# A change to a kernel

A Trainium2 kernel in raw Bass. Each change is traced through the code before it is run; then its result is given, and at the end why.

## The inputs

From the reference program:

~~~python
kernel_name = 'mk_gnn_ffn_d2_gnn_r8_9b8248'
~~~

The reference program's inputs, by name, type and shape:

~~~text
x: float32 [6250, 256]
src: int32 [100000]
dst: int32 [100000]
edge_attr_128: float32 [100000, 128]
L0_gnn_W: float32 [256, 8, 32]
L0_gnn_att_src: float32 [8, 32]
L0_gnn_att_dst: float32 [8, 32]
L0_gnn_bias: float32 [256]
L0_ffn_gamma: float32 [256]
L0_ffn_beta: float32 [256]
L0_ffn_Wr: float32 [256, 8]
L0_ffn_br: float32 [8]
L0_ffn_W1: float32 [8, 256, 512]
L0_ffn_b1: float32 [8, 512]
L0_ffn_W2: float32 [8, 512, 256]
L0_ffn_b2: float32 [8, 256]
L1_gnn_W_edge: float32 [128, 256]
L1_gnn_b_edge: float32 [256]
L1_gnn_W1: float32 [256, 256]
L1_gnn_b1: float32 [256]
L1_gnn_W2: float32 [256, 256]
L1_gnn_b2: float32 [256]
L1_gnn_eps: float32 []
L1_gnn_gamma: float32 [256]
L1_gnn_beta: float32 [256]
L1_ffn_router_w1: float32 [256, 128]
L1_ffn_router_b1: float32 [128]
L1_ffn_router_w2: float32 [128, 6]
L1_ffn_router_b2: float32 [6]
L1_ffn_expert_w1: float32 [6, 256, 256]
L1_ffn_expert_b1: float32 [6, 256]
L1_ffn_expert_w2: float32 [6, 256, 256]
L1_ffn_expert_b2: float32 [6, 256]
L1_ffn_expert_w3: float32 [6, 256, 256]
L1_ffn_expert_b3: float32 [6, 256]
~~~

## The kernel

This version passes the check below. Parts that the changes do not touch are left out, as marked.

~~~python
import concourse.bass as bass
from concourse import mybir
from contextlib import ExitStack
fp32 = mybir.dt.float32
bf16 = mybir.dt.bfloat16
i32 = mybir.dt.int32
u32 = mybir.dt.uint32
ALU = mybir.AluOpType
ACT = mybir.ActivationFunctionType
AX = mybir.AxisListType
P = 128
N = 6250
# ... lines 13 to 74 left out
    before = eng.snap(further + body)
# ... lines 76 to 598 left out
        def _(pe):
            def body(b):
                for j in range(CB):
                    c = b * CB + j
                    pe.wait_ge(ends_ready, 2 * c + 2)
                    for r in range(2):
                        ins = nc.tensor.matmul(ps_e[:, r * P:(r + 1) * P], ends[:, r, :], mem.ident[:, :], start=True, stop=True)
                    ins.then_inc(ends_turned, 1)
                    with pe.Fori(0, NT) as t:
                        pe.wait_ge(inside_ready, c * NT + t + 1)
                        nc.tensor.matmul(ps_n[:, 0:HEADS], inside[:, :], tile_at(mem.a_node, t)[:, 0:HEADS],
                                         start=True, stop=True).then_inc(found, 1)
                    pe.wait_ge(spread_ready, c + 1)
                    for h in range(HEADS):
                        ins = nc.tensor.matmul(ps[:, h * P:(h + 1) * P], spread[:, h, :], mem.ident[:, :], start=True, stop=True)
                    ins.then_inc(turned, 1)
            general(pe, body)
def phase_attention(nc, mem, acc):
    LEAD = 3
    with ExitStack() as ctx:
        sb = lambda n, s, d=fp32: ctx.enter_context(nc.sbuf_tensor(f"at_{n}", s, d))
        sem = lambda n: new_semaphore(nc, mem, ctx, f"at_{n}")
        msg = mem.room[:, :].rearrange("p (s c f) -> p s c f", s=SLOTS, c=SC)
        member = [sb(f"member{k}", [P, CB, P]) for k in range(3)]
        member_t = sb("member_t", [P, RING_T * EB], bf16)
        dst_row = sb("dst_row", [P, 2, EB])
        zeros = sb("zeros", [P, CB * PT], bf16)
        resets = sb("resets", [P, 2, 2, P])
        chain_reset = sb("chain_reset", [1, 2, 2 * P])
        of_dst = sb("of_dst", [P, 2, SC, 2 * HEADS])
        score, shift, above = sb("score", [P, HEADS, SC]), sb("shift", [P, HEADS, SC]), sb("above", [P, HEADS, SC])
        run_f, run_b, run_to, run_max = (sb(n, [P, P]) for n in ("run_f", "run_b", "run_to", "run_max"))
        carry_row, carry_col = sb("carry_row", [1, 2, HEADS, SC]), sb("carry_col", [P, 2])
        bound = sb("bound", [1, 2, HEADS])
        early, fall, scale, scale_1 = (sb(n, [1, HEADS]) for n in ("early", "fall", "scale", "scale_1"))
        ps_a = ctx.enter_context(nc.psum_tensor("at_ps", [P, 3, 512], fp32))
        ps_s = ctx.enter_context(nc.psum_tensor("at_pss", [P, 2, 512], fp32))
        ps_t = ctx.enter_context(nc.psum_tensor("at_pst", [P, 512], fp32))
        ps_c = ctx.enter_context(nc.psum_tensor("at_psc", [P, 512], fp32))
        ps_r = ctx.enter_context(nc.psum_tensor("at_psr", [P, 512], fp32))
        made, marked, spread, taken = sem("made"), sem("marked"), sem("spread"), sem("taken")
        scored, turned, scanned, crossed = sem("scored"), sem("turned"), sem("scanned"), sem("crossed")
        chained, carried, carry_in, turned_back = sem("chained"), sem("carried"), sem("carry_in"), sem("turned_back")
        shifted, weighted, msg_done = sem("shifted"), sem("weighted"), sem("msg_done")
        scale_in, scale_ready, scale_spread, rescaled = sem("scale_in"), sem("scale_ready"), sem("scale_spread"), sem("rescaled")
        first_ready, first_read, first_summed, first_out = \
            sem("first_ready"), sem("first_read"), sem("first_summed"), sem("first_out")
        more_ready, more_read, more_summed, more_out = sem("more_ready"), sem("more_read"), sem("more_summed"), sem("more_out")
        slot_read = sem("slot_read")
        landed = [gather_semaphore(nc, mem, "at_landed" + str(s)) for s in range(SLOTS)]
        reset_in = [sem(f"reset_in{s}") for s in range(2)]
        chain_in = [sem(f"chain_in{s}") for s in range(2)]
        dst_in = [sem(f"dst_in{s}") for s in range(2)]
        CHAINED = 6
        turn = ps_t[:, 0:P]
        turn_back = ps_t[:, P:2 * P]
        cross = [ps_c[0:1, w * VW:w * VW + P] for w in range(2)]
        edge_of = [ps_c[0:1, w * VW + P:(w + 1) * VW] for w in range(2)]
        block = ctx.enter_context(nc.Block())
        def heads_first(tile, h0):
            return tile[:, :, h0:h0 + HEADS].rearrange("p c h -> p h c")
        def weight_col(s):
            return msg[:, s, :, :].rearrange("p c (h w) -> p h c w", w=HW)[:, :, :, HD]
        def steps(eng, do):
            rounds = (NS - LEAD - 1) // SLOTS
            with eng.Fori(0, rounds) as i:
                for s in range(SLOTS):
                    do(SLOTS * i + s, s, i)
            for k in range(rounds * SLOTS, NS):
                do(k, k % SLOTS, k // SLOTS)
        def later(n, k, s, i):
            return k + n, (s + n) % SLOTS, i + (s + n) // SLOTS
        def has(n, k):
            return not isinstance(k, int) or k + n < NS
        def pair_slot(q):
            return (q & (RING_T - 1)) * EB
        def use_of(s, i):
            return 2 * i + s // 2 + 1
        @block.sync
        def _(sp):
            for k in range(NS):
                if k == 1:
                    sp.wait_ge(taken, 1)
                elif k >= 2:
                    sp.wait_ge(scored, 2 * k - 2)
                for b in (2 * k, 2 * k + 1):
                    sp.dma_start(dst_row[:, b % 2, :], mem.dst_flat[b * EB:(b + 1) * EB].partition_broadcast(P)).then_inc(dst_in[b % 2], 16)
                if k >= 2:
                    sp.wait_ge(scanned, 4 * k - 4)
                for w in range(2):
                    at = k * SC * P + w
                    for h in range(HEADS):
                        sp.dma_start(resets[h * SC:(h + 1) * SC, k % 2, w, :],
                                     mem.reset_flat[at:at + SC * P].rearrange("(c e) -> c e", e=P)).then_inc(reset_in[k % 2], 16)
                sp.dma_start(chain_reset[:, k % 2, :], mem.chain_flat[k, :].unsqueeze(0)).then_inc(chain_in[k % 2], 16)
        @block.gpsimd
        def _(pool):
            for k in range(NS):
                s = k % SLOTS
                if k >= SLOTS:
                    pool.wait_ge(slot_read, k - SLOTS + 1)
                for j in range(SC):
                    c = k * SC + j
                    pool.indirect_dma_start(msg[:, s, j, :], None, mem.h_table[:, :],
                                            bass.IndirectOffsetOnAxis(ap=mem.src_idx[:, c:c + 1].bitcast(u32), axis=0))\
                        .then_inc(landed[s], 16)
        @block.vector
        def _(dve):
            dve.sem_inc(spread, RING_T)
            dve.sem_inc(first_read, 2)
            dve.sem_inc(more_read, 1)
            nc.vector.memset(zeros[:, :], 0.0).then_inc(made, 1)
            nc.vector.memset(bound[:, :, :], -BIG).then_inc(made, 1)
            dve.wait_ge(made, 2)
            def mark(dst, b, t):
                return nc.vector.scalar_tensor_tensor(dst[:, :, :], mem.iota_row[:, :].unsqueeze(1).to_broadcast([P, CB, P]),
                                                      col(mem.neg_base, t),
                                                      cols(mem.dst_e, b * CB, CB).unsqueeze(2).to_broadcast([P, CB, P]),
                                                      op0=ALU.subtract, op1=ALU.is_equal)
            def mark_t(k, s, i):
                for p in range(2):
                    b = 2 * k + p
                    first, count, before = pairs_loop(dve, mem, b)
                    with dve.Fori(0, count) as r:
                        q, t = before + r, tile_of(first, r)
                        dve.wait_ge(dst_in[p], 16 * k + 16)
                        dve.wait_ge(spread, q + 1)
                        nc.vector.tensor_scalar(member_t[:, bass.ds(pair_slot(q), EB)], dst_row[:, p, :],
                                                col(mem.node_id, t), None, ALU.is_equal).then_inc(marked, 1)
            def take_spread(k, s):
                for p in range(2):
                    ins = nc.vector.tensor_reduce(of_dst[:, s % 2, p * CB:(p + 1) * CB, :],
                                                  ps_s[:, p, 0:CB * PT].rearrange("p (c k h) -> p c h k", c=CB, k=PARTS),
                                                  AX.X, ALU.add)
                ins.then_inc(taken, 1)
            def scores(k, s, i):
                dve.wait_ge(landed[s], 16 * SC * (i + 1))
                dve.wait_ge(taken, k + 1)
                if not isinstance(k, int) or k > 0:
                    dve.wait_ge(shifted, 2 * k)
                nc.vector.tensor_tensor(score[:, :, :], weight_col(s), heads_first(of_dst[:, s % 2, :, :], 0), ALU.add)\
                    .then_inc(scored, 1)
                dve.wait_ge(scored, 2 * k + 1)
                nc.vector.scalar_tensor_tensor(score[:, :, :], score[:, :, :], NEG_SLOPE, score[:, :, :],
                                               op0=ALU.mult, op1=ALU.max).then_inc(scored, 1)
            def scan_chunks(k, s, i):
                dve.wait_ge(turned, k + 1)
                dve.wait_ge(reset_in[s % 2], 32 * HEADS * use_of(s, i))
                nc.vector.tensor_tensor_scan(run_f[:, :], resets[:, s % 2, 0, :], turn, -BIG, ALU.add, ALU.max).then_inc(scanned, 1)
                nc.vector.tensor_tensor_scan(run_b[:, ::-1], resets[:, s % 2, 1, ::-1], turn[:, ::-1], -BIG,
                                             ALU.add, ALU.max).then_inc(scanned, 1)
            def scan_step(k, s, i):
                dve.wait_ge(crossed, k + 1)
                dve.wait_ge(chain_in[s % 2], 16 * use_of(s, i))
                nc.vector.tensor_tensor_scan(carry_row[:, 0, :, :].rearrange("p h c -> p (h c)"), chain_reset[:, s % 2, 0:P],
                                             cross[0], -BIG, ALU.add, ALU.max).then_inc(chained, 1)
                nc.vector.tensor_tensor_scan(carry_row[:, 1, :, :].rearrange("p h c -> p (h c)")[:, ::-1],
                                             chain_reset[:, s % 2, P:2 * P], cross[1], -BIG, ALU.add, ALU.max).then_inc(chained, 1)
            def flag(k, w):
                return mem.flags[0:1, k, w:w + 1] if isinstance(k, int) else \
                    mem.flags[0:1, bass.ds(k, 1), w:w + 1].rearrange("o k w -> o (k w)")
            def carry_over(k, s, i):
                dve.wait_ge(chained, CHAINED * k + 2)
                nc.vector.scalar_tensor_tensor(early[:, :], carry_row[:, 1, :, 0], flag(k, 1), edge_of[1],
                                               op0=ALU.add, op1=ALU.max).then_inc(chained, 1)
                dve.wait_ge(chained, CHAINED * k + 3)
                nc.vector.tensor_tensor(fall[:, :], bound[:, 0, :], early[:, :], ALU.subtract).then_inc(chained, 1)
                dve.wait_ge(chained, CHAINED * k + 4)
                nc.vector.tensor_scalar(fall[:, :], fall[:, :], 0.0, flag(k, 2), ALU.min, ALU.mult).then_inc(chained, 1)
                nc.vector.scalar_tensor_tensor(bound[:, 0, :], carry_row[:, 0, :, SC - 1], flag(k, 0), edge_of[0],
                                               op0=ALU.add, op1=ALU.max).then_inc(chained, 1)
            def scan_edges(k, s, i):
                dve.wait_ge(carry_in, k + 1)
                nc.vector.tensor_tensor_scan(run_to[:, :], resets[:, s % 2, 0, :], turn, carry_col[:, 0:1],
                                             ALU.add, ALU.max).then_inc(scanned, 1)
                dve.wait_ge(scanned, 4 * k + 3)
                nc.vector.tensor_tensor_scan(run_max[:, ::-1], resets[:, s % 2, 1, ::-1], run_to[:, ::-1], carry_col[:, 1:2],
                                             ALU.add, ALU.max).then_inc(scanned, 1)
            def shift_scores(k, s, i):
                dve.wait_ge(turned_back, k + 1)
                nc.vector.tensor_tensor(above[:, :, :], turn_back.rearrange("p (h c) -> p h c", c=SC),
                                        heads_first(of_dst[:, s % 2, :, :], HEADS), ALU.max).then_inc(shifted, 1)
                dve.wait_ge(shifted, 2 * k + 1)
                nc.vector.tensor_tensor(shift[:, :, :], score[:, :, :], above[:, :, :], ALU.subtract).then_inc(shifted, 1)
            def scale_less_one(k):
                dve.wait_ge(scale_in, k + 1)
                nc.vector.tensor_scalar(scale_1[:, :], scale[:, :], 1.0, None, ALU.subtract).then_inc(scale_ready, 1)
            def mark_first(k, p):
                b = 2 * k + p
                pairs = body_pairs(dve, mem, b)
                dve.wait_ge(first_read, b + 1)
                mark(member[p], b, pairs[0]).then_inc(first_ready, 1)
                return pairs
            def weigh(k, s, quarter):
                dve.wait_ge(weighted, k + 1)
                part = msg[:, s, quarter * HC:(quarter + 1) * HC, :].rearrange("p c (h w) -> p (c h) w", w=HW)
                nc.vector.tensor_tensor(part[:, :, 0:HD], part[:, :, 0:HD],
                                        part[:, :, HD:HW].to_broadcast([P, HC * HEADS, HD]), ALU.mult).then_inc(msg_done, 1)
            def rescale(k, pairs):
                first, _, _, further = pairs
                dve.wait_ge(scale_spread, k + 1)
                dve.wait_ge(first_out, 2 * k + 2)
                dve.wait_ge(more_out, further + 1)
                of_tile = tile_at(acc, first).rearrange("p (h w) -> p h w", w=HW)
                nc.vector.scalar_tensor_tensor(of_tile, ps_r[:, 0:HEADS].unsqueeze(2).to_broadcast([P, HEADS, HW]), 1.0, of_tile,
                                               op0=ALU.add, op1=ALU.mult).then_inc(rescaled, 1)
            def mark_further(k, p, pairs):
                first, count, _, further = pairs
                with dve.If(count > 1):
                    with dve.Fori(1, count) as r:
                        dve.wait_ge(more_read, further + r)
                        mark(member[2], 2 * k + p, tile_of(first, r)).then_inc(more_ready, 1)
            for k in range(2):
                mark_t(k, k, 0)
                _, count, before = pairs_loop(dve, mem, 2 * k + 1)
                dve.wait_ge(spread, before + count + RING_T)
                take_spread(k, k)
            scores(0, 0, 0)
            mark_t(2, 2, 0)
            scan_chunks(0, 0, 0)
            scan_step(0, 0, 0)
            carry_over(0, 0, 0)
# ... lines 821 to 830 stand in the diff
                    scan_chunks(*nxt)
                if has(2, k):
                    take_spread(k + 2, (s + 2) % SLOTS)
                pairs1 = mark_first(k, 1)
                weigh(k, s, 1)
                if has(1, k):
                    scan_step(*nxt)
                    carry_over(*nxt)
                rescale(k, pairs0)
                weigh(k, s, 2)
                if has(1, k):
                    scan_edges(*nxt)
                weigh(k, s, 3)
                if has(1, k):
                    shift_scores(*nxt)
# ... lines 846 to 851 stand in the diff
        @block.tensor
        def _(pe):
            pe.wait_ge(made, 2)
            def spread_scores(k, s, i, free=None):
                for p in range(2):
                    b = 2 * k + p
                    if p == 0:
                        pe.wait_ge(taken, k)
                    ins = nc.tensor.matmul(ps_s[:, p, 0:CB * PT], zeros[:, 0:P], zeros[:, :],
                                           start=True, stop=False, skip_group_check=True)
                    if p == 0 and free is not None:
                        ins.then_inc(free, 1)
                    first, count, before = pairs_loop(pe, mem, b)
                    with pe.Fori(0, count) as r:
                        q, t = before + r, tile_of(first, r)
                        pe.wait_ge(marked, q + 1)
                        for j in range(CB):
                            ins = nc.tensor.matmul(ps_s[:, p, j * PT:(j + 1) * PT], member_t[:, bass.ds(pair_slot(q) + j * P, P)],
                                                   tile_at(mem.parts, t), start=False, stop=True, skip_group_check=True)
                        ins.then_inc(spread, 1)
            def turn_scores(k):
                pe.wait_ge(scored, 2 * k + 2)
                nc.tensor.transpose(turn, score[:, :, :].rearrange("p h c -> p (h c)"), mem.ident[:, :]).then_inc(turned, 1)
            def cross_chunks(k):
                pe.wait_ge(scanned, 4 * k + 2)
                nc.tensor.matmul(ps_c[0:1, 0:VW], run_f[:, P - 1:P], mem.perm[:, 0, :], start=True, stop=False, skip_group_check=True)
                nc.tensor.matmul(ps_c[0:1, VW:2 * VW], run_b[:, 0:1], mem.perm[:, 1, :], start=True, stop=False, skip_group_check=True)
                heads = ps_c[0:1, 0:2 * VW].rearrange("p (w v) -> p w v", v=VW)[:, :, 0:P]\
                    .rearrange("p w (h c) -> p w h c", c=SC)[:, :, :, 0]
                nc.tensor.matmul(heads, mem.ones[0:1, 0:1], bound[:, :, :], start=False, stop=True, skip_group_check=True)\
                    .then_inc(crossed, 1)
            def carry_columns(k):
                pe.wait_ge(chained, CHAINED * k + 2)
                for w in range(2):
                    ins = nc.tensor.matmul(ps_t[:, 2 * P + w:2 * P + w + 1], carry_row[:, w, :, :].rearrange("p h c -> p (h c)"),
                                           mem.ones[0:1, 0:1], start=True, stop=True)
                ins.then_inc(carried, 1)
            def turn_max(k):
                pe.wait_ge(scanned, 4 * k + 4)
                nc.tensor.transpose(turn_back, run_max[:, :], mem.ident[:, :]).then_inc(turned_back, 1)
            def spread_scale(k):
                pe.wait_ge(scale_ready, k + 1)
                pe.wait_ge(first_ready, 2 * k + 1)
                nc.tensor.matmul(ps_r[:, 0:HEADS], member[0][0:1, 0, :], scale_1[:, :], start=True, stop=True).then_inc(scale_spread, 1)
            def products(which, k, s, p, half):
                for j in range(half * HC, (half + 1) * HC):
                    c = p * CB + j
                    ins = nc.tensor.matmul(ps_a[:, which, 0:MSG], member[which][:, j, :], msg[:, s, c, :], start=(j == 0), stop=False)
                return ins
            def first_half(k, s, p, half):
                if half == 0:
                    pe.wait_ge(first_ready, 2 * k + p + 1)
                    pe.wait_ge(first_out, 2 * k + p + 1)
                pe.wait_ge(msg_done, 4 * k + 2 * p + half + 1)
                ins = products(p, k, s, p, half)
                if half == 1:
                    ins.then_inc(first_read, 1)
            def add_so_far(which, t):
                return nc.tensor.matmul(ps_a[:, which, 0:MSG], mem.ident[:, :], tile_at(acc, t), start=False, stop=True)
            def further_tiles(k, s, p, pairs):
                first, count, _, further = pairs
                with pe.If(count > 1):
                    with pe.Fori(1, count) as r:
                        pe.wait_ge(more_ready, further + r)
                        pe.wait_ge(more_out, further + r)
                        products(2, k, s, p, 0)
                        products(2, k, s, p, 1).then_inc(more_read, 1)
                        pe.wait_ge(first_out, 2 * k + 4)
                        add_so_far(2, tile_of(first, r)).then_inc(more_summed, 1)
            spread_scores(0, 0, 0)
            spread_scores(1, 1, 0)
            turn_scores(0)
            spread_scores(2, 2, 0)
# ... lines 925 to 933 stand in the diff
                first_half(k, s, 0, 0)
                if has(1, k):
                    cross_chunks(k + 1)
                first_half(k, s, 0, 1)
                if has(1, k):
                    carry_columns(k + 1)
                pe.wait_ge(rescaled, k + 1)
                add_so_far(0, pairs0[0]).then_inc(first_summed, 1)
                first_half(k, s, 1, 0)
                if has(1, k):
                    turn_max(k + 1)
                first_half(k, s, 1, 1)
                pe.wait_ge(first_out, 2 * k + 3)
# ... lines 947 to 952 stand in the diff
        @block.scalar
        def _(act):
            act.sem_inc(first_out, 2)
            act.sem_inc(more_out, 1)
            def take_carry(k):
                act.wait_ge(carried, k + 1)
                nc.scalar.activation(carry_col[:, :], ps_t[:, 2 * P:2 * P + 2], ACT.Copy).then_inc(carry_in, 1)
            def scale_of(k):
                act.wait_ge(chained, CHAINED * k + 5)
                nc.scalar.activation(scale[:, :], fall[:, :], ACT.Exp).then_inc(scale_in, 1)
            def weights(k, s):
                act.wait_ge(shifted, 2 * k + 2)
                nc.scalar.activation(weight_col(s), shift[:, :, :], ACT.Exp).then_inc(weighted, 1)
            def copy_first(k, p, t):
                act.wait_ge(first_summed, 2 * k + p + 1)
                nc.scalar.activation(tile_at(acc, t), ps_a[:, p, 0:MSG], ACT.Copy).then_inc(first_out, 1)
            def copy_further(k, pairs):
                first, count, _, further = pairs
                with act.If(count > 1):
                    with act.Fori(1, count) as r:
                        act.wait_ge(more_summed, further + r)
                        nc.scalar.activation(tile_at(acc, tile_of(first, r)), ps_a[:, 2, 0:MSG], ACT.Copy).then_inc(more_out, 1)
            take_carry(0)
            scale_of(0)
            weights(0, 0)
            def body(k, s, i):
                pairs0 = body_pairs(act, mem, 2 * k)
                pairs1 = body_pairs(act, mem, 2 * k + 1)
                if has(1, k):
                    take_carry(k + 1)
                    scale_of(k + 1)
                copy_first(k, 0, pairs0[0])
                if has(1, k):
                    weights(k + 1, (s + 1) % SLOTS)
                copy_first(k, 1, pairs1[0])
                copy_further(k, pairs0)
                copy_further(k, pairs1)
            steps(act, body)
def phase_normalize(nc, mem, name, src, dst, bias_ap=None, table=None):
    UN = 7
    with ExitStack() as ctx:
        sb = lambda n, s: ctx.enter_context(nc.sbuf_tensor(f"{name}_{n}", s, fp32))
        sem = lambda n: new_semaphore(nc, mem, ctx, f"{name}_{n}")
        done = sem("done")
        if table is not None:
            bias = sb("bias", [P, D])
            bias_in, stored = sem("bias_in"), sem("stored")
        block = ctx.enter_context(nc.Block())
        if table is not None:
            @block.sync
            def _(sp):
                sp.dma_start(bias[:, :], bias_ap.partition_broadcast(P)).then_inc(bias_in, 16)
                for t in range(0, NT, UN):
                    sp.wait_ge(done, NT + t + UN)
                    sp.dma_start(table[t * P:(t + UN) * P, :].rearrange("(t p) f -> p t f", p=P),
                                 dst[:, t:t + UN, 0:D]).then_inc(stored, 16)
                sp.wait_ge(stored, 16 * (NT // UN))
        @block.vector
        def _(dve):
            with dve.Fori(0, NT // UN) as i:
                for j in range(UN):
                    t = i * UN + j
                    nc.vector.tensor_scalar(tile_at(dst, t, D), tile_at(src, t), col(mem.mean, t), col(mem.rstd, t),
                                            ALU.subtract, ALU.mult).then_inc(done, 1)
            dve.wait_ge(done, NT)
            if table is not None:
                dve.wait_ge(bias_in, 16)
                with dve.Fori(0, NT // UN) as i:
                    for j in range(UN):
                        t = i * UN + j
                        nc.vector.tensor_tensor(tile_at(dst, t, D), tile_at(dst, t, D), bias[:, :], ALU.add).then_inc(done, 1)
                dve.wait_ge(done, 2 * NT)
class Moe:
    pass
def phase_route(nc, mem, a, m, src):
    NE, BUFS = m.experts, 3
    with ExitStack() as ctx:
        sb = lambda n, s, d=fp32: ctx.enter_context(nc.sbuf_tensor(f"{m.name}r_{n}", s, d))
        pb = lambda n, s: ctx.enter_context(nc.psum_tensor(f"{m.name}r_{n}", s, fp32))
        sem = lambda n: new_semaphore(nc, mem, ctx, f"{m.name}r_{n}")
# ... lines 1033 to 1045 left out
        before = sb("before", [P, P])
# ... lines 1047 to 1566 left out
def phase_edge_messages(nc, mem, a, acc):
    RING = 4
    with ExitStack() as ctx:
# ... lines 1570 to 1583 left out
        first_ready, more_ready = sem("first_ready"), sem("more_ready")
# ... lines 1585 to 1626 left out
        def _(dve):
# ... lines 1628 to 1635 left out
            def mark_first(b, s):
                first, _, _ = pairs_loop(dve, mem, b)
                mark(member[s % 2], b, first).then_inc(first_ready, 1)
# ... lines 1639 to 1651 left out
            mark(member[0], 0, first).then_inc(first_ready, 1)
# ... lines 1653 to 1666 left out
        def _(pe):
# ... lines 1668 to 1702 left out
            def body(b, s, i):
# ... lines 1704 to 1708 left out
                pe.wait_ge(first_ready, b + 1)
# ... lines 1710 to 1965 left out
~~~

## The check

Each version is built for the chip and then run in the instruction-level simulator with its race detector on. The run must end, and the outputs must be finite and agree with the reference within bounds. A version can fail by a data race, a semaphore race, a deadlock, NaN or inf, wrong values, a read of memory that it has not written, or a refusal by the build. The simulator fills memory that was never written with NaN and refuses most reads of bytes that still belong to an earlier tile. The race detector takes semaphore waits and drains, with what follows from them, as order. Queue order serves between TensorE's matmuls and transposes, except in the row-tile case below; on another engine it does not order a compute instruction's write after an earlier compute instruction's read, whatever the distance. It also counts as data races, when nothing orders them, two engines on one PSUM bank and 32-partition quadrant, reads included; two matmuls from different row tiles of one tiling mode into one bank and quadrant; and two Pool instructions in which different Q7 cores both read or both write the same 16 partitions, the cores being counted from each operand's start partition. A wait on an engine's compute instruction covers its earlier compute instructions. Most reads of SBUF or PSUM bytes last written under another tensor's name are refused, padding included.

## Change 1, to the kernel above

~~~diff
--- before.py
+++ after.py
@@ -821,10 +821,9 @@
             scan_edges(0, 0, 0)
             shift_scores(0, 0, 0)
             scale_less_one(0)
+            scores(1, 1, 0)
             def body(k, s, i):
                 nxt = later(1, k, s, i)
-                if has(1, k):
-                    scores(*nxt)
                 pairs0 = mark_first(k, 0)
                 weigh(k, s, 0)
                 if has(1, k):
@@ -846,6 +845,8 @@
                     scale_less_one(k + 1)
                 mark_further(k, 0, pairs0)
                 mark_further(k, 1, pairs1)
+                if has(2, k):
+                    scores(*later(2, k, s, i))
                 if has(LEAD, k):
                     mark_t(*later(LEAD, k, s, i))
             steps(dve, body)
@@ -925,9 +926,8 @@
             cross_chunks(0)
             carry_columns(0)
             turn_max(0)
+            turn_scores(1)
             def body(k, s, i):
-                if has(1, k):
-                    turn_scores(k + 1)
                 pairs0 = body_pairs(pe, mem, 2 * k)
                 pairs1 = body_pairs(pe, mem, 2 * k + 1)
                 spread_scale(k)
@@ -947,6 +947,8 @@
                 add_so_far(1, pairs1[0]).then_inc(first_summed, 1)
                 further_tiles(k, s, 0, pairs0)
                 further_tiles(k, s, 1, pairs1)
+                if has(2, k):
+                    turn_scores(k + 2)
                 if has(LEAD, k):
                     spread_scores(*later(LEAD, k, s, i), slot_read)
             steps(pe, body)
~~~

### Trace

1. The diff, in order.
 - DVE prologue: adds `scores(1, 1, 0)` after `scale_less_one(0)` (`score`, `scored`).
 - DVE body head: drops `scores(*nxt)`.
 - DVE body tail: adds `scores(*later(2, k, s, i))` before `mark_t(*later(LEAD, ...))`.
 - PE prologue: adds `turn_scores(1)` after `turn_max(0)` (`turn` in `ps_t`, `turned`).
 - PE body head: drops `turn_scores(k + 1)`.
 - PE body tail: adds `turn_scores(k + 2)` before `spread_scores(*later(LEAD, ...), slot_read)`.

2. Is `score`, a single buffer, overwritten too early? `scores(m)` waits `shifted >= 2*m`. The prologue call has m=1 and needs 2, which `shift_scores(0)` supplies. The tail of body 0 has m=2 and needs 4, which `shift_scores(1)` supplies earlier in that body. The transpose of the old `score` is covered by the `turned` wait in `scan_chunks`. This closes, on the last trips also: `has(2, k)` stops at k+2 = NS-1, so every m is still made once.

3. Is `turn` overwritten early? `turn_scores(k+2)` waits `scored >= 2k+6`, the second instruction of `scores(k+2)`. DVE issues that after `scan_edges(k+1)`, the last reader of `turn`, and after `shift_scores(k+1)`, the reader of `turn_back`. The ScalarE read of `ps_t` is covered by `carry_in`. At k=0 the value 6 comes at DVE's tail. Closed.

4. Can the tails wait on each other? DVE's `mark_further` needs `more_read`, from PE's `further_tiles`, which precede `turn_scores`. `scores(2)` needs `taken` 3, from `take_spread(2)` in DVE body 0. `spread_scores(3)` needs `taken` 3 and `marked`, from `mark_t(3)` right after `scores(2)`. No cycle shows.

5. What else did the moved `scored` order? SP reads it: `sp.wait_ge(scored, 2 * k - 2)`, and then overwrites both halves of `dst_row` for step k. `mark_t(k-1)` reads those halves. Values by hand:
 - k=2 needs 2: `scores(0)`, issued after `mark_t(1)`. Covered.
 - k=3 needs 4: `scores(1)`, now late in the prologue, after `mark_t(2)`. Covered.
 - k=4 needs 6: `scores(2)`. In the old order it opened body 1, after `mark_t(3)` of body 0. Now it stands in body 0 directly before `mark_t(3)`.

 So `mark_t(3)` reads `dst_row[:, p, :]` for batches 6 and 7 while SP is free to load batches 8 and 9 over them. The earlier SP wait, `scanned >= 8` at k=3, is met by `scan_edges(1)`, earlier still. Nothing orders the load after the reads, and SP never waits on `dst_in`, so the loads for steps 3 and 4 are unordered too. `mark_t(3)` waits `dst_in[p] >= 64`, which increments of the step-4 load could help fill. The Trainium skill's DMA page warns of two transfers in flight sharing a semaphore.

6. What did the moved `turned` order? `take_spread` has no printed wait of its own. In a body it follows `scan_chunks(*nxt)`, which waits `turned >= k+2`.
 - Old order: `turn_scores(k+1)` opened PE body k, after `spread_scores(k+2)` at the tail of body k-1, so that wait covered the spread matmuls.
 - New order, body 0: `turn_scores(1)` follows `spread_scores(2)` in the prologue, so `take_spread(2)` is covered.
 - New order, body 1: `scan_chunks(2)` needs `turned` 3, from `turn_scores(2)` at the tail of PE body 0, before `spread_scores(3, ...)`.

 Could another wait cover `take_spread(3)`? `mark_first(1, 0)` needs `first_read` 3, the initial 2 plus one from body 0's first half. `weigh(1, 1, 0)` needs `weighted` 2. In `mark_t(3)`, `spread >= q + 1` starts with credit `RING_T` and covers only older pairs. None reaches the last matmul of `spread_scores(3)`.

7. Result of step 6: DVE may reduce `ps_s[:, p, 0:CB * PT]` for step 3 while PE still writes that bank. The PSUM page of the Trainium skill counts a TensorE write beside a VectorE read in one bank and quadrant as a collision. Partial sums could also be taken as finished.

8. Weighing. Two orderings vanish around the tail of body 0 and the head of body 1: SP's load over `dst_row`, and DVE's read of `ps_s`. Both are missing edges on every schedule. The shared `dst_in` count is a consequence that shows only as the increments land; wrong values would come later. The forecast is a data race, on `dst_row` or on the `ps_s` banks.

Verdict before the run: it fails with a data race (chance of passing: 3 in 100).

### Result

The version failed with a data race.

~~~text
RaceCondition: Single-core race (core 0)
WRITE(at_dst_row) without proper synchronization with prior op READ(at_dst_row) which is DVE instruction #248, but this WRITE is only synchronized with DVE instructions through #247. The current op is SDMA packets on HWDGE queue of SP (qSPDynamicHW) engines 0,1,2,3,4,5,6,7,8,9,10,11,12,13,14,15 (#104 on engine 0).
Prior Instruction I-6175 : DVE TensorScalarPtr out=[dt.bfloat16@at_member_t_set:R[DVE_tmp_6173][[4096, 128], [1, 1024]]] in=[dt.float32@at_dst_row_set:[[2048, 128], [1, 1024]], dt.float32@node_id_set:R[DVE_tmp_6182][[49, 128], [1, 1]]] op0=AluOpType.is_equal reverse0=False op1=AluOpType.bypass reverse1=False apply_transpose=False is_tensor_scalar_addr=False is_scalar_tensor_tensor=False is_tensor_tensor_scan=False negate_second_output=False  update:S[at_marked]++1
Current Instruction I-2243 :  SP DMACopy wait:S[at_scored]>=6 out=[dt.float32@at_dst_row_set:[[2048, 128], [1, 1024]]] in=[dt.float32@dst_flat_set+8192:[[0, 128], [1, 1024]]] queue=qSPDynamicHW mode=Copy oob_is_err=True cce_op=AluOpType.bypass single_packet=False ant_dge_precooked=True  update:S[at_dst_in0]+=16
~~~

## Trying a fix

Step 5 found it: `at_scored>=6` with offset 8192 is batch 8, k=4, over `mark_t(3)`'s read. `taken >= k`, from `take_spread(k-1)`, follows `mark_t(k-1)` and precedes `mark_t(k)`, prologue included. Step 6's lost edge returns by turning scores after `spread_scores`; DVE keeps its early `scores`.

~~~diff
--- before.py
+++ after.py
@@ -678,8 +678,6 @@
         def _(sp):
             for k in range(NS):
-                if k == 1:
-                    sp.wait_ge(taken, 1)
-                elif k >= 2:
-                    sp.wait_ge(scored, 2 * k - 2)
+                if k >= 1:
+                    sp.wait_ge(taken, k)
                 for b in (2 * k, 2 * k + 1):
                     sp.dma_start(dst_row[:, b % 2, :], mem.dst_flat[b * EB:(b + 1) * EB].partition_broadcast(P)).then_inc(dst_in[b % 2], 16)
@@ -948,8 +946,8 @@
                 further_tiles(k, s, 0, pairs0)
                 further_tiles(k, s, 1, pairs1)
+                if has(LEAD, k):
+                    spread_scores(*later(LEAD, k, s, i), slot_read)
                 if has(2, k):
                     turn_scores(k + 2)
-                if has(LEAD, k):
-                    spread_scores(*later(LEAD, k, s, i), slot_read)
             steps(pe, body)
         @block.scalar
~~~

`taken >= 4` comes from body 1, after `mark_t(3)`, so the load of batch 8 is ordered, and `dst_in` cannot mix two steps. `turned` 3 now follows `spread_scores(3)`, which covers `take_spread(3)`. The new risk is a cycle: `spread_scores(k+3)` needs `mark_t(k+3)`, whose load needs `taken` k+3 from earlier in body k, and no DVE wait there needs `turn_scores(k+2)`. None closes; a hidden hazard of the moved `scores` remains possible. Chance of passing: 91 in 100.

The patched version passed the check.

The run confirms that the printed order passes with both hunks together; it does not show which hunk is needed, and the patched version was not run on a chip. By the code the patch cures both lost orderings. It gives up the TensorE part: `turn_scores(k + 2)` again follows `spread_scores` of step k+3, while DVE keeps the early `scores`. A wait on `spread` before `take_spread` could have kept that part.

## Why change 1 failed

The rule is the check's: a write must be ordered after another engine's earlier reads by waits or drains, with what follows from them, and a count proves only what precedes its increment. In the passing kernel `scores(2)` opened DVE body 1, after `mark_t(3)` at the tail of body 0, so its count also proved that `dst_row` had been read.

A chip could be harmed: engines synchronise only through semaphores, so the DMA may overwrite rows still to be compared. The Trainium skill's DMA page adds that two transfers in flight on one semaphore can satisfy a wait early, here `dst_in`.

The trace in hindsight. Step 5 decided it, and the result names exactly its pair of accesses, for half 0. Recounts agree: `scanned` 8 at k=3, `taken` 3, `first_read` 3, `turned` 3.

The second fault of steps 6 and 7, `take_spread(3)` against `spread_scores(3)`, was never shown by a run, since the message stops at `dst_row`. It holds by the printed code. In the patched version `turn_scores(2)` follows `spread_scores(3)` on TensorE, so the `turned` wait in `scan_chunks(2)` covers those matmuls again. The `dst_in` doubt was likewise not run on its own; `taken >= k` now keeps each load behind the reads of the step before. The `dst_row` finding is borne out by the message. The second fault also assumes that the helpers `pairs_loop` and `body_pairs`, whose lines are mostly left out, make no wait that covers `spread_scores(3)`.

To carry over. When an instruction that increments a semaphore is moved earlier on its queue, list every wait on that semaphore, on other engines too, and check which neighbouring reads or writes the old position silently covered.
